# A change to a kernel

A Trainium2 kernel in raw Bass. Each change is traced through the code before it is run; then its result is given, and at the end why.

## The inputs

From the reference program:

~~~python
kernel_name = 'mk_flamingo_gated_d1_seqx_r8_0825c8'
~~~

The reference program's inputs, by name, type and shape:

~~~text
x: float32 [16, 64, 256]
ctx_1024: float32 [16, 64, 128]
g_xattn: float32 [1]
g_ffn: float32 [1]
L0_xattn_Wq: float32 [256, 2048]
L0_xattn_Wk: float32 [128, 2048]
L0_xattn_Wv: float32 [128, 2048]
L0_xattn_Wo: float32 [2048, 256]
L0_xattn_gq: float32 [128]
L0_xattn_gk: float32 [128]
L0_ffn_ln1_w: float32 [256]
L0_ffn_ln2_w: float32 [256]
L0_ffn_wq: float32 [256, 2048]
L0_ffn_wk: float32 [256, 2048]
L0_ffn_wv: float32 [256, 2048]
L0_ffn_wo: float32 [2048, 256]
L0_ffn_gate_w: float32 [16, 256]
L0_ffn_eg_w: float32 [16, 176, 256]
L0_ffn_eu_w: float32 [16, 176, 256]
L0_ffn_ed_w: float32 [16, 256, 176]
L0_ffn_sg_w: float32 [352, 256]
L0_ffn_su_w: float32 [352, 256]
L0_ffn_sd_w: float32 [256, 352]
~~~

## The kernel

This version passes the check below. Parts that the changes do not touch are left out, as marked.

~~~python
from contextlib import ExitStack
import concourse.bass as bass
from concourse import mybir
F32 = mybir.dt.float32
F32R = mybir.dt.float32r
ALU = mybir.AluOpType
ACT = mybir.ActivationFunctionType
AX = mybir.AxisListType.X
P = 128
LN_EXP = "natural_log_exp_and_others"
SEQ = 64
HALVES = 2
# ... lines 13 to 21 left out
class Unit:
    def __init__(self, plan, kind, half, offset, j=0):
        self.plan, self.kind, self.half, self.offset, self.j = plan, kind, half, offset, j
        self.count = plan.counts[kind]
        self.i = j * 2 + offset
        before = half * self.count + offset
# ... lines 28 to 31 left out
        self.first = self.static and self.i == 0
        self.last = self.static and self.i == self.count - 1
        self.very_first = self.first and half == 0
# ... lines 35 to 37 left out
        self.needs_tokens, self.tokens_number = self.first, self.stage_number + 1
# ... lines 39 to 44 left out
    def prev(self):
        if not self.first:
# ... lines 47 to 51 left out
    def done(self, back=0):
        return self.j * 2 + (self.half * self.count + self.offset + 1 - back)
# ... lines 54 to 68 left out
            body(Unit(self, kind, half, 2, j))
        for i in range(1 + 2 * looped, self.counts[kind]):
            body(Unit(self, kind, half, i))
def plan_of(heads, chunks, shared_chunks):
    pieces = {}
    def beside(kind, half, start, names, step):
        for n, name in enumerate(names.split()):
            pieces[kind, half, start + n] = (name, step)
    beside("a", 0, heads - 4, "stats norm turn", ("x", 1))
    beside("a", 1, heads - 7, "stats norm sums root scale turn", ("y", 0))
    beside("b", 0, heads - 7, "stats norm sums root scale turn", ("y", 1))
    experts = "sums root scale turn logits equals ties better ranks best weights spread"
    beside("b", 1, heads - 13, experts, ("t", 0))
    beside("m", 0, chunks - 14, experts, ("t", 1))
    beside("m", 0, chunks - 2, "blend", ("t", 0))
    beside("m", 1, chunks - shared_chunks - 1, "blend", ("t", 1))
    stages = [(kind, half) for kind in "abm" for half in range(HALVES)]
    return Plan(stages, {"a": heads, "b": heads, "m": chunks},
                {"a": heads - 2, "b": heads - 2, "m": chunks - shared_chunks - 1}, pieces)
def flamingo_layer(nc, x, ctx_t, ctx, head_a, head_b, pair_v, chunk_m, small, out, shared_units):
    TOK, D = x.shape
    H = head_a.shape[0]
# ... lines 91 to 97 stand in the diff
    NT = HT // P
    KD = D // P
    SPB = P // SEQ
    NS = HT // SEQ
    SCALE = float(P) ** -0.5
    UNITS = 2 * P // E
    GROUPS = 2
    SHARED = -(-shared_units // P)
    assert C == P and D == 2 * P and HT == 512
    AQ, AK, AV, AO = 0, D, 0, C
    A1, A2 = D + P, C + D
    B1, B2 = 2 * D, D
    PAIR = 2 * P
    MG, MU = 0, D
    M1, M2 = 2 * D, D
    SM_GQ, SM_GK, SM_LN1, SM_LN2, SM_GX, SM_GF, SM_GATE = 0, 1, 2, 4, 6, 7, 8
    SM_ID = SM_GATE + KD * E
    SM_MASK = SM_ID + P
    SM_TIE = SM_MASK + SEQ
    SM_W = SM_TIE + E * E
    with ExitStack() as stack:
        def sb(name, shape, dt=F32):
            return stack.enter_context(nc.sbuf_tensor(name, shape, dt))
        def psum(name):
            return stack.enter_context(nc.psum_tensor(name, [P, 512], F32))
        def sem(name):
            return stack.enter_context(nc.semaphore(name))
        sm = sb("sm", [P, SM_W])
        ident = sm[:, SM_ID:SM_ID + P]
        xs = sb("xs", [P, HALVES, NT, D])
        ys = sb("ys", [P, HALVES, NT, D])
        ctx_sb = sb("ctx_sb", [P, HALVES * NT, C])
        ctxt = sb("ctxt", [P, TOK])
        ctxt_hi, ctxt_lo = sb("ctxt_hi", [P, TOK], F32R), sb("ctxt_lo", [P, TOK], F32R)
        xt = sb("xt", [P, KD, HT])
# ... lines 133 to 139 stand in the diff
        gqk = sb("gqk", [P, 1])
        raw_a1 = [sb(f"raw_a1_{p}", [P, A1]) for p in range(2)]
        raw_a2 = [sb(f"raw_a2_{p}", [P, A2]) for p in range(2)]
        raw_b1 = [sb(f"raw_b1_{p}", [P, B1]) for p in range(2)]
        raw_b2 = [sb(f"raw_b2_{p}", [P, B2]) for p in range(2)]
        raw_m1 = [sb(f"raw_m1_{p}", [P, M1]) for p in range(2)]
        raw_m2 = [sb(f"raw_m2_{p}", [P, M2]) for p in range(2)]
        def halves_of(name, shape):
            return [[sb(f"{name}_{part}{p}", shape, F32R) for p in range(2)] for part in ("hi", "lo")]
        wq_hi, wq_lo = halves_of("wq", [P, D])
        wk_hi, wk_lo = halves_of("wk", [P, D])
        wo_hi, wo_lo = halves_of("wo", [P, D])
        raw_v = sb("raw_v", [P, KD * PAIR])
# ... lines 153 to 159 stand in the diff
        ln_qk, r_qk = sb("ln_qk", [P, NT, SEQ]), sb("r_qk", [P, NT, SEQ])
        sc = sb("sc", [P, NT, SEQ])
        sc_max = sb("sc_max", [P, NT])
        sc_sub = sb("sc_sub", [P, NT, SEQ])
        ex = sb("ex", [P, NT, SEQ])
        ex_sum, ex_inv = sb("ex_sum", [P, NT]), sb("ex_inv", [P, NT])
        attn = sb("attn", [P, NT, P])
        attn_t = sb("attn_t", [P, HT])
        pv_hi, pv_lo = halves_of("pv", [P, HT])
        gs, gu, hh = sb("gs", [P, HT]), sb("gu", [P, HT]), sb("hh", [P, HT])
        unit_w = [sb(f"unit_w{h}", [P, GROUPS, HT]) for h in range(HALVES)]
        bn = sb("bn", [P, NT, 6])
        mv = sb("mv", [P, NT, 2])
        ms = sb("ms", [P, NT])
        st = sb("st", [P, 8, NT])
        junk = sb("junk", [P, D])
        rt = sb("rt", [P, 6, NT, E])
        rmax = sb("rmax", [P, 4, NT])
        pair1, pair2 = sb("pair1", [P, NT, E, E]), sb("pair2", [P, NT, E, E])
        cw = sb("cw", [P, NT, E, UNITS])
        acc = [psum("acc0"), psum("acc1")]
        bank_q, bank_k, bank_v = psum("bank_q"), psum("bank_k"), psum("bank_v")
        bank_s, bank_t, bank_p = psum("bank_s"), psum("bank_t"), psum("bank_p")
        ld_small, ld_ctx = sem("ld_small"), sem("ld_ctx")
        ld_ctxt = [sem(f"ld_ctxt{h}") for h in range(HALVES)]
        ld_x = [[sem(f"ld_x{h}_{t}") for t in range(NT)] for h in range(HALVES)]
        ld_a1 = [sem(f"ld_a1_{p}") for p in range(2)]
        ld_a2 = [sem(f"ld_a2_{p}") for p in range(2)]
        ld_b1 = [sem(f"ld_b1_{p}") for p in range(2)]
        ld_b2 = [sem(f"ld_b2_{p}") for p in range(2)]
        ld_v = sem("ld_v")
        ld_m1 = [sem(f"ld_m1_{p}") for p in range(2)]
        ld_m2 = [sem(f"ld_m2_{p}") for p in range(2)]
# ... lines 193 to 199 stand in the diff
                       "pv_done pv_hi pv_lo wo_done")
        M = stage_sems("m", "wg_hi wg_lo wu_hi wu_lo wd_hi wd_lo g_done u_done silu weighted hh hh_hi hh_lo down")
        dve, act = Counter(sem("dve_step")), Counter(sem("act_step"))
        pe_tr = sem("pe_tr")
        pe_gate = sem("pe_gate")
        pe_cw = sem("pe_cw")
        tok_ready = sem("tok_ready")
        cw_ready = sem("cw_ready")
        var_ready, rough = sem("var_ready"), sem("rough")
        y_ready = sem("y_ready")
        xt_ready, xt_hi_ready, xt_lo_ready = sem("xt_ready"), sem("xt_hi_ready"), sem("xt_lo_ready")
        logits_sub, logits_exp = sem("logits_sub"), sem("logits_exp")
        unit_w_ready = sem("unit_w_ready")
        acc_free = sem("acc_free")
        setup_pool, setup_dve, setup_act = sem("setup_pool"), sem("setup_dve"), sem("setup_act")
        ctxt_hi_ready, ctxt_lo_ready = sem("ctxt_hi_ready"), sem("ctxt_lo_ready")
        down_part = sem("down_part")
        out_ready = sem("out_ready")
        def tiles(ap):
            return ap.rearrange("p (t n) -> p t n", t=NT)
        stages = {"a": A, "b": B, "m": M}
        plan = plan_of(H, CH, SHARED)
        STAGES = plan.stages
        PREP = {(step, half): n for n, (step, half) in enumerate((s_, h_) for s_ in "xyt" for h_ in range(HALVES))}
# ... lines 224 to 226 left out
        def turn_banks(u):
            return (bank_p, {"a": bank_v, "b": bank_s, "m": bank_t}[u.kind])
        def gate_bank(u):
            return (bank_q, bank_v)[u.parity]
        def up_bank(u):
            return (bank_k, bank_s)[u.parity]
        block = stack.enter_context(nc.Block())
        @block.sync
        def _(sp):
# ... lines 236 to 245 left out
            def load_v(first):
                pair = first.j + first.offset // 2
# ... lines 248 to 258 left out
            sp.dma_start(ctxt[:, 0:HT], ctx_t[:, 0:HT]).then_inc(ld_ctxt[0], 16)
# ... lines 260 to 263 left out
            sp.dma_start(ctxt[:, HT:TOK], ctx_t[:, HT:TOK]).then_inc(ld_ctxt[1], 16)
# ... lines 265 to 288 left out
            refill("a", 0, [(load_a1, (A["wq_lo"], A["wk_lo"])), (load_a2, (A["vo_done"],))])
            refill("a", 1, [(load_a1, (A["wq_lo"], A["wk_lo"]))])
            for half in range(HALVES):
                refill("b", half, [(load_b1, (B["wq_lo"], B["wk_lo"])), (load_b2, (B["wo_lo"],))])
# ... lines 293 to 300 left out
        def _(pe):
            def project(bank, w_hi, w_lo, m_hi, m_lo, chunks=KD):
                n = 0
                for k in range(chunks):
                    cols = slice(k * P, (k + 1) * P)
# ... lines 306 to 321 left out
            def output(u):
# ... lines 323 to 339 left out
                for t in range(NT):
                    tok = slice(t * P, (t + 1) * P)
                    for w, m in ((hi, w_hi), (hi, w_lo), (lo, w_hi)):
                        last = nc.tensor.matmul(acc[t // 2][:, (t % 2) * D:(t % 2 + 1) * D], w[:, tok], m,
# ... lines 344 to 347 left out
            def project_gate(u):
# ... lines 349 to 351 left out
                project(gate_bank(u), wq_hi[u.parity], wq_lo[u.parity], tokens_hi(u), tokens_lo(u)).then_inc(M["g_done"], 1)
            def project_up(u):
# ... lines 354 to 356 left out
                project(up_bank(u), wk_hi[u.parity], wk_lo[u.parity], tokens_hi(u), tokens_lo(u)).then_inc(M["u_done"], 1)
            def project_first(u):
                if u.needs_tokens:
                    pe.wait_ge(xt_lo_ready, u.tokens_number)
                if u.kind == "a":
                    pe.wait_ge(A["wq_lo"], u.done())
                    project(bank_q, wq_hi[u.parity], wq_lo[u.parity], tokens_hi(u), tokens_lo(u)).then_inc(A["q_done"], 1)
                elif u.kind == "b":
                    pe.wait_ge(B["wq_lo"], u.done())
                    project(bank_q, wq_hi[u.parity], wq_lo[u.parity], tokens_hi(u), tokens_lo(u)).then_inc(B["q_done"], 1)
# ... lines 367 to 369 left out
            def project_keys(u):
                if u.kind == "a":
                    pe.wait_ge(A["wk_lo"], u.done())
                    if u.needs_tokens:
                        pe.wait_ge(ctxt_lo_ready, u.half + 1)
                    toks = slice(u.half * HT, (u.half + 1) * HT)
                    project(bank_k, wk_hi[u.parity], wk_lo[u.parity], lambda k: ctxt_hi[:, toks], lambda k: ctxt_lo[:, toks], 1)\
                        .then_inc(A["k_done"], 1)
                elif u.kind == "b":
                    pe.wait_ge(B["wk_lo"], u.done())
                    project(bank_k, wk_hi[u.parity], wk_lo[u.parity], tokens_hi(u), tokens_lo(u)).then_inc(B["k_done"], 1)
            def project_values(first, second_tiles):
                number = first.pair_number()
                pe.wait_ge(B["wv_lo"], number)
                if second_tiles:
                    pe.wait_ge(B["vs"], number * 2 - 1)
                for b in range(NT // 2):
                    t = b + second_tiles * (NT // 2)
                    n = 0
                    for k in range(KD):
                        x_hi, x_lo = (x[first.half][:, k, t * P:(t + 1) * P] for x in (xt_hi, xt_lo))
                        cols = slice(k * PAIR, (k + 1) * PAIR)
                        for m, w in ((x_hi, wv_hi), (x_hi, wv_lo), (x_lo, wv_hi)):
                            last = nc.tensor.matmul(bank_v[:, b * PAIR:(b + 1) * PAIR], m, w[:, cols],
                                                    start=n == 0, stop=n == 3 * KD - 1)
                            n += 1
                last.then_inc(B["v_done"], 1)
            def value_out(u):
                pe.wait_ge(ld_a2[u.parity], u.loads())
                nc.tensor.matmul(bank_v[:, 0:D], raw_a2[u.parity][:, AV:AV + C], raw_a2[u.parity][:, AO:AO + D],
                                 start=True, stop=True).then_inc(A["vo_done"], 1)
# ... lines 401 to 419 stand in the diff
                pe.wait_ge(stage["qt"], u.done())
                pe.wait_ge(stage["kt"], u.done())
                if u.kind == "a":
                    pe.wait_ge(A["ln_k"], u.done())
                for b in range(NS):
                    tok = slice(b * SEQ, (b + 1) * SEQ)
                    t, s = b // SPB, b % SPB
                    last = nc.tensor.matmul(bank_s[s * SEQ:(s + 1) * SEQ, t * SEQ:(t + 1) * SEQ], qt[:, tok], kt[:, tok],
                                            start=True, stop=True)
                last.then_inc(stage["scores"], 1)
            def turn_attn(u):
                stage = stages[u.kind]
                pe.wait_ge(stage["norm_hi"], u.done())
                for t in range(NT):
                    last = nc.tensor.transpose(bank_t[:, t * P:(t + 1) * P], attn[:, t, :], ident)
                last.then_inc(stage["t_done"], 1)
            def attn_values(u):
                stage = stages[u.kind]
                if u.kind == "a" and u.very_first:
                    pe.wait_ge(ld_ctx, 16)
                pe.wait_ge(stage["attn_t"], u.done())
                if u.kind == "b" and not u.odd:
                    pe.wait_ge(B["vs"], u.pair_number() * 2)
                for t in range(NT):
                    value = ctx_sb[:, u.half * NT + t, :] if u.kind == "a" else vs[:, t, u.odd * P:(u.odd + 1) * P]
                    last = nc.tensor.matmul(bank_p[:, t * P:(t + 1) * P], value, attn_t[:, t * P:(t + 1) * P],
                                            start=True, stop=True)
                last.then_inc(stage["pv_done"], 1)
            def turn_tokens(step, banks):
                pe.wait_ge(tok_ready, PREP[step] + 1)
                for k, bank in enumerate(banks):
                    for t in range(NT):
                        last = nc.tensor.transpose(bank[:, t * P:(t + 1) * P], hn[:, t, k * P:(k + 1) * P], ident)
                last.then_inc(pe_tr, 1)
            def prepare(u):
                piece, step = piece_at(u)
                if piece in ("turn", "spread") and u.kind == "b":
                    pe.wait_ge(B["scaled"], u.done())
# ... lines 458 to 460 left out
                if piece == "logits":
                    pe.wait_ge(xt_ready, step[1] + 1)
                    pe.wait_ge(xt_lo_ready, PREP[step] + 1)
                    for t in range(NT):
                        for k in range(KD):
                            last = nc.tensor.matmul(bank_p[:, t * E:(t + 1) * E], xt[:, k, t * P:(t + 1) * P],
                                                    sm[:, SM_GATE + k * E:SM_GATE + (k + 1) * E],
                                                    start=k == 0, stop=k == KD - 1)
                    last.then_inc(pe_gate, 1)
                    return [(logits_sub, step[1] + 1)]
                if piece == "spread":
                    pe.wait_ge(cw_ready, step[1] + 1)
                    for g, bank in enumerate(turn_banks(u)):
                        experts = slice(g * E // GROUPS, (g + 1) * E // GROUPS)
                        for t in range(NT):
                            last = nc.tensor.transpose(bank[:, t * P:(t + 1) * P],
                                                       cw[:, t, experts, :].rearrange("p e n -> p (e n)"), ident)
                    last.then_inc(pe_cw, 1)
                    return [(unit_w_ready, step[1] + 1)]
                return []
            def head(u):
                prev, nxt = u.prev(), u.next()
                scores(u)
                if prev and prev.deferred:
                    attn_values(prev)
                if nxt.kind == "a":
                    project_keys(nxt)
                project_first(nxt)
                second_tiles = u.kind == "b" and not u.odd
                if second_tiles:
                    project_values(u, True)
                if u.kind == "a":
                    pe.wait_ge(A["ln_q"], u.done())
                if prev:
                    pe.wait_ge(stages[prev.kind]["pv_lo"], prev.done())
# ... lines 496 to 501 stand in the diff
                if values_of_a and not held:
                    value_out(u)
                if nxt.kind == "a":
                    norm_k(nxt)
                turn_attn(u)
                if nxt.kind == "b" and second_tiles:
                    project_keys(nxt)
                for semaphore, value in held:
                    pe.wait_ge(semaphore, value)
# ... lines 511 to 517 stand in the diff
                    attn_values(u)
                if u.first:
                    clear_acc(u)
            def chunk(u):
                prev, nxt = u.prev(), u.next()
                if u.very_first:
                    project_gate(nxt)
                    output(prev)
                    project_up(nxt)
                elif nxt:
                    project_first(nxt)
                prepare(u)
                if u.first:
                    clear_acc(u)
                output(u)
            pe.wait_ge(setup_pool, SETUP)
            for _ in range(WARM_UP):
                nc.tensor.matmul(bank_s[:], zeros[:, 0:P], zeros[:], start=True, stop=True)
            pe.wait_ge(ld_small, 16)
            start = first_unit("a", 0)
            project_keys(start)
            turn_tokens(("x", 0), (bank_p, bank_t))
            for _ in range(WARM_UP // 2):
                nc.tensor.matmul(bank_s[:], zeros[:, 0:P], zeros[:], start=True, stop=True)
# ... lines 542 to 547 stand in the diff
        def _(act_e):
            def rough_root(step):
                act_e.wait_ge(var_ready, PREP[step] + 1)
                act.link(act_e, nc.scalar.activation(st[:, 1, :], st[:, 0, :], ACT.Ln))
                nc.scalar.activation(st[:, 1, :], st[:, 1, :], ACT.Exp, scale=-0.5).then_inc(rough, 1)
            def mean_squares(source):
                for t in range(NT):
                    act.link(act_e, nc.scalar.activation(junk[:], source[:, t, :], ACT.Square, scale=float(D) ** -0.5,
                                                         accum_out=ms[:, t:t + 1]))
            def root_of_squares():
                act.link(act_e, nc.scalar.activation(st[:, 1, :], ms[:], ACT.Ln, bias=eps6[:, 0:1]))
                nc.scalar.activation(st[:, 1, :], st[:, 1, :], ACT.Exp, scale=-0.5).then_inc(rough, 1)
            def take_tokens(step, banks):
                kind, half = step
                act_e.wait_ge(pe_tr, PREP[step] + 1)
                if kind == "t" and half:
                    act_e.wait_ge(pe_gate, half)
                for k, bank in enumerate(banks):
                    def take(target):
                        if kind == "x":
                            return nc.scalar.activation(target[:, k, :], bank[:], ACT.Copy)
                        col = (SM_LN1 if kind == "y" else SM_LN2) + k
                        return nc.scalar.activation(target[:, k, :], bank[:], ACT.Identity, scale=sm[:, col:col + 1])
# ... lines 571 to 575 left out
            def prepare(u):
# ... lines 577 to 580 left out
                    if u.kind == "m":
                        act_e.preload_act_table_set(LN_EXP)
                    root_of_squares()
                if piece == "sums":
                    if step[0] == "y":
                        act_e.wait_ge(y_ready, step[1] + 1)
                    else:
                        act_e.wait_ge(acc_free, STAGES.index(("b", step[1])) * 2 + 2)
                    mean_squares(ys[:, step[1]])
                if piece == "turn":
                    take_tokens(step, turn_banks(u))
                if piece == "logits":
                    act_e.wait_ge(logits_sub, step[1] + 1)
                    nc.scalar.activation(rt[:, 1], rt[:, 0], ACT.Exp).then_inc(logits_exp, 1)
                if piece == "spread":
                    act_e.wait_ge(pe_cw, step[1] + 1)
                    for g, bank in enumerate(turn_banks(u)):
                        last = nc.scalar.activation(unit_w[step[1]][:, g, :], bank[:], ACT.Copy)
                    last.then_inc(unit_w_ready, 1)
            def square_q(u):
                act_e.wait_ge(A["q_done"], u.done())
                nc.scalar.activation(sq_q[:], bank_q[:], ACT.Square, scale=SCALE).then_inc(A["sq_q"], 1)
# ... lines 603 to 609 stand in the diff
                if u.kind == "b":
                    act_e.wait_ge(B["k_done"], u.done())
                    nc.scalar.activation(kt[:], bank_k[:], ACT.Copy).then_inc(B["kt"], 1)
            def take_v(first, second_tiles):
                act_e.wait_ge(B["v_done"], first.pair_number() * 2 - (not second_tiles))
                at = second_tiles * (NT // 2)
                nc.scalar.activation(vs[:, at:at + NT // 2, :], bank_v[:].rearrange("p (t n) -> p t n", n=PAIR),
# ... lines 617 to 623 stand in the diff
                    .then_inc(A["ln_k"], 1)
            def roots(u):
                act_e.wait_ge(A["ln_qk"], u.done())
                nc.scalar.activation(r_qk[:], ln_qk[:], ACT.Exp, scale=-0.5).then_inc(A["r_qk"], 1)
            def take_values(u):
                stage = stages[u.kind]
                act_e.wait_ge(stage["pv_done"], u.done())
                nc.scalar.activation(pv_hi[u.parity][:], bank_p[:], ACT.Copy).then_inc(stage["pv_hi"], 1)
            def gate(u):
                act_e.wait_ge(M["g_done"], u.done())
                if not u.very_first:
                    act_e.wait_ge(M["weighted"], u.done(1))
                nc.scalar.activation(gs[:], gate_bank(u)[:], ACT.Silu).then_inc(M["silu"], 1)
            def split_hidden(u):
                act_e.wait_ge(M["hh"], u.done())
                if not u.in_first_pair:
                    act_e.wait_ge(M["down"], u.done(2))
                nc.scalar.activation(pv_hi[u.parity][:], hh[:], ACT.Copy).then_inc(M["hh_hi"], 1)
            def head(u):
                stage, nxt = stages[u.kind], u.next()
                if u.prev() and u.prev().deferred:
                    take_values(u.prev())
# ... lines 646 to 669 left out
                if u.kind == "a" and u.half == 0:
                    act_e.wait_ge(A["vo_done"], u.done())
                    nc.scalar.activation(vo_hi[:, bass.ds(u.i, 1), :].squeeze(1), bank_v[:, 0:D], ACT.Copy)\
# ... lines 673 to 686 left out
            def split_up(u, user):
                act_e.wait_ge(M["u_done"] if user.kind == "m" else B["k_done"], user.done())
                act_e.wait_ge(ld_m1[u.parity], u.loads())
                nc.scalar.activation(wk_hi[u.parity][:], raw_m1[u.parity][:, MU:MU + D], ACT.Copy).then_inc(M["wu_hi"], 1)
# ... lines 691 to 704 left out
            def split_context(half):
                act_e.wait_ge(ld_ctxt[half], 16)
                toks = slice(half * HT, (half + 1) * HT)
# ... lines 708 to 713 left out
            act_e.wait_ge(setup_pool, SETUP)
# ... lines 715 to 718 left out
            take_tokens(("x", 0), (bank_p, bank_t))
# ... lines 720 to 727 left out
        def _(v):
# ... lines 729 to 743 left out
            def prepare_piece(piece, step, u=None):
# ... lines 745 to 767 left out
                if piece == "scale":
# ... lines 769 to 775 left out
                if piece == "turn":
                    for k, bank in enumerate(turn_banks(u) if u else (bank_p, bank_t)):
# ... lines 778 to 786 left out
                if piece == "logits":
                    v.wait_ge(pe_gate, half + 1)
                    logits = bank_p[:, 0:NT * E].rearrange("p (t e) -> p t e", e=E)
# ... lines 790 to 817 left out
            def split_pv(u):
                stage = stages[u.kind]
                v.wait_ge(stage["pv_hi"], u.done())
                nc.vector.tensor_tensor(pv_lo[u.parity][:], bank_p[:], pv_hi[u.parity][:], ALU.subtract).then_inc(stage["pv_lo"], 1)
            def softmax(u):
# ... lines 823 to 825 left out
                v.wait_ge(stage["scores"], u.done())
                found = tiles(bank_s[:, 0:NT * SEQ])
                if u.kind == "a":
                    nc.vector.tensor_tensor(sc[:], found, r_qk[:], ALU.mult).then_inc(A["scaled"], 1)
                else:
                    mask = sm[:, SM_MASK:SM_MASK + SEQ].unsqueeze(1).to_broadcast([P, NT, SEQ])
                    nc.vector.scalar_tensor_tensor(sc[:], found, SCALE, mask, ALU.mult, ALU.add).then_inc(B["scaled"], 1)
                v.wait_ge(stage["scaled"], u.done())
                nc.vector.tensor_reduce(sc_max[:], sc[:], AX, ALU.max).then_inc(stage["max"], 1)
                if u.prev() and u.prev().deferred:
                    split_pv(u.prev())
                v.wait_ge(stage["max"], u.done())
                nc.vector.tensor_tensor(sc_sub[:], sc[:], sc_max[:].unsqueeze(2).to_broadcast([P, NT, SEQ]),
                                        ALU.subtract).then_inc(stage["sub"], 1)
                v.wait_ge(stage["exp"], u.done())
                nc.vector.tensor_reduce(ex_sum[:], ex[:], AX, ALU.add).then_inc(stage["sum"], 1)
                v.wait_ge(stage["sum"], u.done())
                nc.vector.reciprocal(ex_inv[:], ex_sum[:]).then_inc(stage["inv"], 1)
                v.wait_ge(stage["inv"], u.done())
                for s, signal in ((0, stage["norm_lo"]), (1, stage["norm_hi"])):
                    rows = slice(s * SEQ, (s + 1) * SEQ)
                    nc.vector.tensor_tensor(attn[rows, :, s * SEQ:(s + 1) * SEQ], ex[rows],
                                            ex_inv[rows].unsqueeze(2).to_broadcast([SEQ, NT, SEQ]), ALU.mult)\
                        .then_inc(signal, 1)
            def take_q(u):
                if u.kind == "a":
                    v.wait_ge(A["sq_q"], u.done())
                    nc.vector.tensor_copy(qt[:], bank_q[:]).then_inc(A["qt"], 1)
# ... lines 854 to 859 stand in the diff
                if u.kind == "a":
                    v.wait_ge(ld_a1[u.parity], u.loads())
                    nc.vector.tensor_copy(wq_hi[u.parity][:], raw_a1[u.parity][:, AQ:AQ + D]).then_inc(A["wq_hi"], 1)
                elif u.kind == "b":
                    v.wait_ge(ld_b1[u.parity], u.loads())
                    nc.vector.tensor_copy(wq_hi[u.parity][:], raw_b1[u.parity][:, 0:D]).then_inc(B["wq_hi"], 1)
                else:
                    v.wait_ge(ld_m1[u.parity], u.loads())
                    nc.vector.tensor_copy(wq_hi[u.parity][:], raw_m1[u.parity][:, MG:MG + D]).then_inc(M["wg_hi"], 1)
            def split_second(u, user):
                if user:
                    v.wait_ge(M["u_done"] if user.kind == "m" else stages[user.kind]["k_done"], user.done())
                if u.kind == "a":
                    nc.vector.tensor_copy(wk_hi[u.parity][:, 0:P], raw_a1[u.parity][:, AK:AK + P]).then_inc(A["wk_hi"], 1)
                elif u.kind == "b":
                    nc.vector.tensor_copy(wk_hi[u.parity][:], raw_b1[u.parity][:, D:2 * D]).then_inc(B["wk_hi"], 1)
            def split_values(first):
                number = first.pair_number()
                if not first.very_first:
                    v.wait_ge(B["v_done"], (number - 1) * 2)
                v.wait_ge(ld_v, number * 16)
                nc.vector.tensor_copy(wv_hi[:], raw_v[:]).then_inc(B["wv_hi"], 1)
# ... lines 882 to 886 left out
            def weigh_gate(u):
                if u.needs_tokens:
                    v.wait_ge(unit_w_ready, u.half + 1)
                if u.static and u.i >= CH - SHARED:
                    weights = ones[:].to_broadcast([P, HT])
# ... lines 892 to 904 left out
            def read_acc(last):
# ... lines 906 to 908 left out
                for b in range(2):
                    two = slice(2 * b, 2 * b + 2)
                    part = acc[b][:].rearrange("p (t d) -> p t d", d=D)
                    if kind == "m" and b == 0:
                        v.wait_ge(down_part, half + 1)
                    if kind == "m" and b == 1:
                        v.wait_ge(M["down"], last.done())
                    if kind == "b":
                        add = nc.vector.tensor_tensor(ys[:, half, two], part, ys[:, half, two], ALU.add)
                    else:
                        gate = tg[:, 0:1] if kind == "a" else tg[:, 1:2]
                        add = nc.vector.scalar_tensor_tensor(xs[:, half, two], part, gate, xs[:, half, two],
                                                             ALU.mult, ALU.add)
                    add.then_inc(out_ready if kind == "m" else acc_free, 1)
                if kind != "m":
                    v.wait_ge(acc_free, STAGES.index((kind, half)) * 2 + 2)
            def head(u):
                prev, nxt = u.prev(), u.next()
                after = nxt.next()
                softmax(u)
                turning = piece_at(u)[0] == "turn"
# ... lines 930 to 935 stand in the diff
                if nxt.kind == "m":
                    weigh_gate(nxt)
                    multiply_up(nxt)
                if u.first and prev:
                    read_acc(prev)
                if not turning:
                    prepare_piece(*piece_at(u), u)
                if u.kind == "b":
                    split_out(u)
                if u.kind == "a" and u.half == 0:
                    v.wait_ge(A["vo_hi"], u.done())
                    this = bass.ds(u.i, 1)
                    nc.vector.tensor_tensor(vo_lo[:, this, :].squeeze(1), bank_v[:, 0:D], vo_hi[:, this, :].squeeze(1),
                                            ALU.subtract).then_inc(A["vo_lo"], 1)
                if after.kind == "b" and not after.odd:
                    split_values(after)
                if not u.deferred:
                    split_pv(u)
            def chunk(u):
                nxt = u.next()
                after = nxt.next() if nxt else None
# ... lines 957 to 962 left out
                with_scalar = piece_at(u)[0] in ("turn", "logits", "spread")
                if not with_scalar:
                    prepare_piece(*piece_at(u), u)
                if nxt:
                    weigh_gate(nxt)
                    multiply_up(nxt)
                if nxt:
                    split_hidden(nxt)
                if with_scalar:
                    prepare_piece(*piece_at(u), u)
                if u.last:
                    read_acc(u)
            prepare_piece("stats", ("x", 0))
            v.wait_ge(ld_small, 16)
            v.wait_ge(setup_pool, SETUP)
            nc.vector.scalar_tensor_tensor(gqk[:], sm[:, SM_GQ:SM_GQ + 1], SCALE, sm[:, SM_GK:SM_GK + 1],
                                           ALU.mult, ALU.mult).then_inc(setup_dve, 1)
            start = first_unit("a", 0)
            split_first(start, None)
            split_second(start, None)
            v.wait_ge(setup_act, 1)
# ... lines 984 to 989 stand in the diff
                run_units(v, kind, half, chunk if kind == "m" else head)
        @block.gpsimd
        def _(pool):
            def rest(lo, raw, hi, signal):
                nc.gpsimd.tensor_tensor(lo, raw, hi, ALU.subtract).then_inc(signal, 1)
            def split_first(u):
                if u.kind == "a":
                    pool.wait_ge(A["wq_hi"], u.done())
                    rest(wq_lo[u.parity][:], raw_a1[u.parity][:, AQ:AQ + D], wq_hi[u.parity][:], A["wq_lo"])
                elif u.kind == "b":
                    pool.wait_ge(B["wq_hi"], u.done())
                    rest(wq_lo[u.parity][:], raw_b1[u.parity][:, 0:D], wq_hi[u.parity][:], B["wq_lo"])
                else:
                    pool.wait_ge(M["wg_hi"], u.done())
                    rest(wq_lo[u.parity][:], raw_m1[u.parity][:, MG:MG + D], wq_hi[u.parity][:], M["wg_lo"])
            def split_second(u):
                if u.kind == "a":
                    pool.wait_ge(A["wk_hi"], u.done())
                    rest(wk_lo[u.parity][:, 0:P], raw_a1[u.parity][:, AK:AK + P], wk_hi[u.parity][:, 0:P], A["wk_lo"])
                elif u.kind == "b":
                    pool.wait_ge(B["wk_hi"], u.done())
                    rest(wk_lo[u.parity][:], raw_b1[u.parity][:, D:2 * D], wk_hi[u.parity][:], B["wk_lo"])
                else:
                    pool.wait_ge(M["wu_hi"], u.done())
                    rest(wk_lo[u.parity][:], raw_m1[u.parity][:, MU:MU + D], wk_hi[u.parity][:], M["wu_lo"])
            def split_values(first):
                pool.wait_ge(B["wv_hi"], first.pair_number())
                rest(wv_lo[:], raw_v[:], wv_hi[:], B["wv_lo"])
            def split_out(u):
                if u.kind == "b":
                    pool.wait_ge(B["wo_hi"], u.done())
                    rest(wo_lo[u.parity][:], raw_b2[u.parity][:], wo_hi[u.parity][:], B["wo_lo"])
# ... lines 1022 to 1031 stand in the diff
                nc.gpsimd.tensor_tensor(ln_qk[:], ln_k[:], ln_q[:].unsqueeze(2).to_broadcast([P, NT, SEQ]), ALU.add)\
                    .then_inc(A["ln_qk"], 1)
# ... lines 1034 to 1040 stand in the diff
                    add_logs(nxt)
                if u.kind == "b":
                    split_out(u)
                if after.kind == "b" and not after.odd:
                    split_values(after)
            def chunk(u):
                nxt = u.next()
                after = nxt.next() if nxt else None
                if u.very_first:
                    split_out(u)
                if after:
                    split_first(after)
                    split_second(after)
                if nxt:
                    split_out(nxt)
            nc.gpsimd.memset(zeros[:].bitcast(F32), 0.0).then_inc(setup_pool, 1)
            nc.gpsimd.memset(ones[:], 1.0).then_inc(setup_pool, 1)
# ... lines 1058 to 1067 stand in the diff
                rest(ctxt_lo[:, toks], ctxt[:, toks], ctxt_hi[:, toks], ctxt_lo_ready)
            start = first_unit("a", 0)
# ... lines 1070 to 1076 stand in the diff
            split_context(1)
            for kind, half in STAGES:
                run_units(pool, kind, half, chunk if kind == "m" else head)
_INS = ["x", "ctx_t", "ctx", "head_a", "head_b", "pair_v", "chunk_m", "small"]
def lay_out(i, np):
    a = {k: np.asarray(v) for k, v in i.items()}
    f = np.float32
    x = a["x"].reshape(-1, a["x"].shape[-1])
    D = x.shape[1]
    ctx = a["ctx_1024"].reshape(x.shape[0], -1)
    C = ctx.shape[1]
    K = D // P
    def in_heads(w, chunks):
        h = w.shape[1] // P
        return w.reshape(chunks, P, h, P).transpose(2, 1, 0, 3).reshape(h, P, chunks * P)
    def out_heads(w):
        return w.reshape(-1, P, w.shape[1])
    wv_t = a["L0_xattn_Wv"].reshape(C, -1, P).transpose(1, 2, 0)
    head_a = np.concatenate([in_heads(a["L0_xattn_Wq"], K), in_heads(a["L0_xattn_Wk"], 1), wv_t,
                             out_heads(a["L0_xattn_Wo"])], axis=2)
    head_b = np.concatenate([in_heads(a["L0_ffn_wq"], K), in_heads(a["L0_ffn_wk"], K),
                             out_heads(a["L0_ffn_wo"])], axis=2)
    wv = a["L0_ffn_wv"]
    pair_v = wv.reshape(K, P, -1, 2 * P).transpose(2, 1, 0, 3).reshape(-1, P, K * 2 * P)
    E, I, _ = a["L0_ffn_eg_w"].shape
    units = 2 * P // E
    def in_chunks(experts, shared):
        e = experts.reshape(2, E // 2, I // units, units, D).transpose(2, 0, 1, 3, 4).reshape(E * I, D)
        pad = np.zeros((-shared.shape[0] % P, D), f)
# ... lines 1106 to 1109 left out
    chunk_m = np.concatenate([in_heads(gate.T, K), in_heads(up.T, K), down.reshape(-1, P, D)], axis=2)
    query, key = np.arange(P)[:, None] % SEQ, np.arange(SEQ)[None]
    mask = np.where(key <= query, f(0), f(-1e30)).astype(f)
    tie = np.tril(np.ones((E, E), f), -1).reshape(1, -1)
# ... lines 1114 to 1118 left out
        np.eye(P, dtype=f), mask, np.broadcast_to(tie, (P, E * E))], axis=1)
# ... lines 1120 to 1131 left out
~~~

## The check

Each version is built for the chip and then run in the instruction-level simulator with its race detector on. The run must end, and the outputs must be finite and agree with the reference within bounds. A version can fail by a data race, a semaphore race, a deadlock, NaN or inf, wrong values, a read of memory that it has not written, or a refusal by the build. The simulator fills memory that was never written with NaN and refuses most reads of bytes that still belong to an earlier tile.

## Change 1, to the kernel above

~~~diff
--- before.py
+++ after.py
@@ -91,7 +91,8 @@
     C = ctx.shape[1]
     CH = chunk_m.shape[0]
     E = 16
-    SETUP = 8
+    SETUP = 6
+    GROUP = 32
     TOP = 6
     WARM_UP = 20
     HT = TOK // HALVES
@@ -133,7 +134,7 @@
         xt_hi = [sb(f"xt_hi{h}", [P, KD, HT], F32R) for h in range(HALVES)]
         xt_lo = [sb(f"xt_lo{h}", [P, KD, HT], F32R) for h in range(HALVES)]
         hn = sb("hn", [P, NT, D])
-        ones, ones_of = sb("ones", [P, 1]), sb("ones_of", [P, SPB, P], F32R)
+        ones, ones_w = sb("ones", [P, 1]), sb("ones_w", [P, SEQ])
         zeros = sb("zeros", [P, 512], F32R)
         eps5, eps6 = sb("eps5", [P, 1]), sb("eps6", [P, 1])
         tg = sb("tg", [P, 2])
@@ -153,7 +154,7 @@
         wv_hi, wv_lo = sb("wv_hi", [P, KD * PAIR], F32R), sb("wv_lo", [P, KD * PAIR], F32R)
         vo_hi, vo_lo = sb("vo_hi", [P, H, D], F32R), sb("vo_lo", [P, H, D], F32R)
         sq_q, sq_k = sb("sq_q", [P, HT]), sb("sq_k", [P, HT])
-        sq_k_hi, sq_k_lo = sb("sq_k_hi", [P, HT], F32R), sb("sq_k_lo", [P, HT], F32R)
+        rows_q = sb("rows_q", [P, P])
         qt, kt = sb("qt", [P, HT]), sb("kt", [P, HT])
         vs = sb("vs", [P, NT, PAIR])
         ln_k, ln_q = sb("ln_k", [P, NT, SEQ]), sb("ln_q", [P, NT])
@@ -193,7 +194,7 @@
         st_out = sem("st_out")
         def stage_sems(tag, names):
             return {n: sem(f"{tag}_{n}") for n in names.split()}
-        A = stage_sems("a", "wq_hi wq_lo wk_hi wk_lo q_done k_done sq_q sq_k sq_k_hi sq_k_lo qt kt scores scaled max "
+        A = stage_sems("a", "wq_hi wq_lo wk_hi wk_lo q_done k_done sq_q sq_k rows_done rows qt kt scores scaled max "
                        "sub exp sum inv norm_lo norm_hi t_done attn_t vo_done vo_hi vo_lo ssk_done ssq_done ln_q "
                        "ln_k ln_qk r_qk pv_done pv_hi pv_lo wo_done")
         B = stage_sems("b", "wq_hi wq_lo wk_hi wk_lo wv_hi wv_lo wo_hi wo_lo q_done k_done v_done qt kt vs scores scaled max sub exp sum inv norm_lo norm_hi t_done attn_t "
@@ -401,19 +402,21 @@
             def norm_q(u):
                 pe.wait_ge(A["sq_q"], u.done())
                 for t in range(NT):
-                    last = nc.tensor.matmul(bank_v[:, D + t:D + t + 1], sq_q[:, t * P:(t + 1) * P], ones[:],
+                    rows = slice(t * GROUP, (t + 1) * GROUP)
+                    last = nc.tensor.matmul(bank_v[rows, D:D + P], ones_w[:, 0:GROUP], sq_q[:, t * P:(t + 1) * P],
                                             start=True, stop=True)
-                last.then_inc(A["ssq_done"], 1)
+                last.then_inc(A["rows_done"], 1)
+            def turn_q(u):
+                pe.wait_ge(A["rows"], u.done())
+                nc.tensor.transpose(bank_v[:, D + P:D + 2 * P], rows_q[:], ident).then_inc(A["ssq_done"], 1)
             def norm_k(u):
-                pe.wait_ge(A["sq_k_lo"], u.done())
+                pe.wait_ge(A["sq_k"], u.done())
                 if not u.very_first:
                     pe.wait_ge(A["scaled"], u.done(1))
                 for s in range(SPB):
-                    for part, square in enumerate((sq_k_hi, sq_k_lo)):
-                        keys = square[:].rearrange("p (t s k) -> p t s k", s=SPB, k=SEQ)[:, :, s, :]
-                        first, final = s + part == 0, s + part == SPB
-                        last = nc.tensor.matmul(bank_s[:, NT * SEQ:2 * NT * SEQ], ones_of[:, s, :], keys,
-                                                start=first, stop=final)
+                    keys = sq_k[:].rearrange("p (t s k) -> p t s k", s=SPB, k=SEQ)[:, :, s, :]
+                    last = nc.tensor.matmul(bank_s[s * SEQ:(s + 1) * SEQ, NT * SEQ:2 * NT * SEQ], ones_w[:], keys,
+                                            start=True, stop=True)
                 last.then_inc(A["ssk_done"], 1)
             def scores(u):
                 stage = stages[u.kind]
@@ -496,6 +499,8 @@
                 held = prepare(u)
                 if prev:
                     output(prev)
+                if nxt.kind == "a":
+                    norm_q(nxt)
                 if nxt.kind == "b" and not second_tiles:
                     project_keys(nxt)
                 values_of_a = u.kind == "a" and u.half == 0
@@ -511,7 +516,7 @@
                 if values_of_a and held:
                     value_out(u)
                 if nxt.kind == "a":
-                    norm_q(nxt)
+                    turn_q(nxt)
                 if nxt.kind == "b" and not second_tiles:
                     project_values(nxt, False)
                 if not u.deferred:
@@ -542,6 +547,7 @@
             project_first(start)
             norm_q(start)
             norm_k(start)
+            turn_q(start)
             for kind, half in STAGES:
                 run_units(pe, kind, half, chunk if kind == "m" else head)
         @block.scalar
@@ -603,7 +609,6 @@
             def square_k(u):
                 act_e.wait_ge(A["k_done"], u.done())
                 nc.scalar.activation(sq_k[:], bank_k[:], ACT.Square, scale=SCALE).then_inc(A["sq_k"], 1)
-                nc.scalar.activation(sq_k_hi[:], bank_k[:], ACT.Square, scale=SCALE).then_inc(A["sq_k_hi"], 1)
             def take_k(u):
                 if u.kind == "a":
                     nc.scalar.activation(kt[:], bank_k[:], ACT.Identity, scale=gqk[:, 0:1]).then_inc(A["kt"], 1)
@@ -617,7 +622,8 @@
                                      ACT.Copy).then_inc(B["vs"], 1)
             def log_q(u):
                 act_e.wait_ge(A["ssq_done"], u.done())
-                nc.scalar.activation(ln_q[:], bank_v[:, D:D + NT], ACT.Ln, bias=eps5[:, 0:1]).then_inc(A["ln_q"], 1)
+                sums = bank_v[:, D + P:D + 2 * P].rearrange("p (t c) -> p t c", c=GROUP)[:, :, 0]
+                nc.scalar.activation(ln_q[:], sums, ACT.Ln, bias=eps5[:, 0:1]).then_inc(A["ln_q"], 1)
             def log_k(u):
                 act_e.wait_ge(A["ssk_done"], u.done())
                 nc.scalar.activation(ln_k[:], tiles(bank_s[:, NT * SEQ:2 * NT * SEQ]), ACT.Ln, bias=eps5[:, 0:1])\
@@ -854,6 +860,9 @@
                 if u.kind == "b":
                     v.wait_ge(B["q_done"], u.done())
                     nc.vector.tensor_copy(qt[:], bank_q[:]).then_inc(B["qt"], 1)
+            def take_rows(u):
+                v.wait_ge(A["rows_done"], u.done())
+                nc.vector.tensor_copy(rows_q[:], bank_v[:, D:D + P]).then_inc(A["rows"], 1)
             def split_first(u, user):
                 if user:
                     v.wait_ge(M["g_done"] if user.kind == "m" else stages[user.kind]["q_done"], user.done())
@@ -930,6 +939,8 @@
                 if turning:
                     prepare_piece(*piece_at(u), u)
                 take_q(nxt)
+                if nxt.kind == "a":
+                    take_rows(nxt)
                 split_first(after, u)
                 if after.kind != "m":
                     split_second(after, u)
@@ -984,6 +995,7 @@
             prepare_piece("norm", ("x", 0))
             prepare_piece("turn", ("x", 0))
             take_q(start)
+            take_rows(start)
             split_first(start.next(), None)
             split_second(start.next(), None)
             for kind, half in STAGES:
@@ -1022,10 +1034,6 @@
                 else:
                     pool.wait_ge(M["wd_hi"], u.done())
                     rest(wo_lo[u.parity][:], raw_m2[u.parity][:], wo_hi[u.parity][:], M["wd_lo"])
-            def split_squares(u):
-                if u.kind == "a":
-                    pool.wait_ge(A["sq_k_hi"], u.done())
-                    rest(sq_k_lo[:], sq_k[:], sq_k_hi[:], A["sq_k_lo"])
             def add_logs(u):
                 pool.wait_ge(A["ln_k"], u.done())
                 pool.wait_ge(A["ln_q"], u.done())
@@ -1034,7 +1042,6 @@
             def head(u):
                 nxt = u.next()
                 after = nxt.next()
-                split_squares(nxt)
                 split_first(after)
                 split_second(after)
                 if nxt.kind == "a":
@@ -1058,10 +1065,7 @@
             nc.gpsimd.memset(attn[:], 0.0).then_inc(setup_pool, 1)
             nc.gpsimd.memset(eps5[:], 1e-5).then_inc(setup_pool, 1)
             nc.gpsimd.memset(eps6[:], 1e-6).then_inc(setup_pool, 1)
-            nc.gpsimd.memset(ones_of[:].bitcast(F32), 0.0).then_inc(setup_pool, 1)
-            pool.wait_ge(setup_pool, SETUP - SPB)
-            for s in range(SPB):
-                nc.gpsimd.memset(ones_of[:, s, s * SEQ:(s + 1) * SEQ].bitcast(F32), 1.0).then_inc(setup_pool, 1)
+            nc.gpsimd.memset(ones_w[:], 1.0).then_inc(setup_pool, 1)
             def split_context(half):
                 pool.wait_ge(ctxt_hi_ready, half + 1)
                 toks = slice(half * HT, (half + 1) * HT)
@@ -1070,7 +1074,6 @@
             split_first(start)
             split_second(start)
             split_context(0)
-            split_squares(start)
             split_first(start.next())
             split_second(start.next())
             add_logs(start)
~~~

### Trace

1. Hunks in order.
- SETUP goes 8 to 6; GROUP = 32 is new.
- SBUF: `ones_of` is replaced by `ones_w` [128,64]; `sq_k_hi`/`sq_k_lo` by `rows_q` [128,128].
- Semaphores: `sq_k_hi`, `sq_k_lo` leave; `rows_done`, `rows` come.
- PE `norm_q` writes bank_v[32t:32t+32, 256:384]; new `turn_q` writes bank_v[:, 384:512]; `norm_k` writes bank_s[64s:64s+64, 256:512] with one fp32 matmul per s.
- PE head: `norm_q(nxt)` moves up, directly behind `output(prev)`; `turn_q(nxt)` takes its old place. The start sequence gains `turn_q(start)`.
- ACT: `square_k` loses its second activation; `log_q` reads a strided view of bank_v[:, 384:512].
- DVE: `take_rows` copies bank_v[:, 256:384] to `rows_q`, after `take_q`, in the head and at the start.
- Pool: `split_squares` and its calls go; the memsets of `ones_of` become one of `ones_w`.

2. Does the SETUP count match? The increments are zeros, ones, attn, eps5, eps6, ones_w: six. The old ones were those five plus one zero memset and SPB = 2 ones memsets, eight. PE waits for `SETUP` before any use of `ones_w`, so its first read is ordered and written.

3. Is the arithmetic of norm_q right? lhsT is `ones_w[:, 0:32]` (K=128, M=32), rhs is `sq_q[:, t*P:(t+1)*P]` (N=128). For t=0 rows 0-31 hold the sums of tokens 0-127; t=1 rows 32-63; t=3 rows 96-127. Each output starts at 0/32/64/96, the column tile positions the Trainium skill allows in its TensorE page. All 128 rows and 128 columns are written, so `rows_q` is full. The transpose gives out[token, 32t+r], and `rearrange(... c=GROUP)[:, :, 0]` picks columns 0, 32, 64, 96: [128,4], matching `ln_q`. Each start=True clears only its own quadrant's bits, and nothing in bank_v is midway through accumulation there when the kind is a. Values are right if nothing disturbs them.

4. norm_k: s=0 writes rows 0-63, s=1 rows 64-127, each [64, 4*64=256] from a [p, t, k] view. The old form summed zero-padded ones columns into the same rows. Equal result, each a single matmul with start and stop. Operands are both fp32, output 256 fp32 in one bank. Legal.

5. Do the removed Pool steps leave a wait behind? `pe.wait_ge(A["sq_k_lo"])` became `A["sq_k"]`, which ACT still increments once per unit. No printed line waits on sq_k_hi or sq_k_lo any more. For the reuse of `sq_k`: ACT waits k_done(nxt), incremented by project_keys(nxt), which PE issues after norm_k(u) from the preceding head. Matmuls complete in program order, so norm_k has finished reading. `sq_q` is the same through q_done.

6. `rows_q` reuse: take_rows(nxt) waits rows_done(nxt), which follows turn_q(u) on PE; its read of `rows_q` is over. The counts rise once per a unit: start gives 1, the next gives 2, and so on, equal to done().

7. Is there a circular wait? DVE in head u: softmax(u), take_q(nxt), take_rows(nxt). PE reaches norm_q(nxt) before turn_attn(u), needing sq_q(nxt) from ACT. rows_done(nxt) then also needs the `ln_q` wait and prepare(u), and output(prev), whose inputs belong to the earlier unit. turn_q(nxt) waits `rows`, which needs DVE past softmax. PE has issued scores(u) already. No cycle in the printed lines. ACT's head order (lines 646 to 669) is left out.

8. Who else holds bank_v when norm_q(nxt) now runs? `turn_banks(u)` for kind "a" is `(bank_p, bank_v)`. The plan places `beside("a", 0, heads - 4, "stats norm turn", ...)`: turn at index heads-2, and for half 1 start heads-7 with turn sixth, index heads-2 again. At that unit nxt is heads-1, kind a, so the branch `if nxt.kind == "a": norm_q(nxt)` is taken.

9. PE trip at u = heads-2: `held = prepare(u)` issues turn_tokens, whose second bank gets `bank[:, t*P:(t+1)*P]` for t=0..3, all 512 columns of bank_v; then pe_tr increments. Next is output(prev), then norm_q(nxt), writing columns 256:384, the transposed tokens of tile t=2, k=1. The waits `for semaphore, value in held: pe.wait_ge(...)` come only after turn_attn. Before the change norm_q stood behind them. value_out shows the same need: `if values_of_a and not held` issues early, `and held` issues late.

10. Does another wait cover it? norm_q waits `A["sq_q"]` at nxt.done(), an ACT increment that needs q_done(nxt); PE issued project_first(nxt) before prepare(u). The readers of the turned tokens are ACT (`take_tokens(step, turn_banks(u))`) and DVE (`prepare_piece`, `for k, bank in enumerate(turn_banks(u) ...)`). Even if ACT's hidden order puts take_tokens before square_q, DVE's turn stands behind all of softmax(u), and no printed wait of PE before norm_q names a DVE step of this head. The wait on norm_hi is in turn_attn, later. Lines 323 to 339 of output(prev) are left out, but they serve the previous unit. So PE overwrites bank_v[:, 256:384] with no order against DVE's read of it.

11. A second place: with nothing held in half 0, norm_q(nxt) increments rows_done and value_out(u) follows after a wait on ld_a2 only. It writes bank_v[:, 0:256] while DVE's take_rows reads bank_v[:, 256:384]. The PSUM page says such accesses by two engines to one bank and quadrant collide, even at disjoint columns. That is another unordered pair, if the detector judges by bank. turn_q against ACT's read of bank_v[:, 0:D] for vo_hi would be of the same sort, unless ACT's left-out order puts log_q(nxt) before that read, and the old norm_q had that exposure too, so this place is weaker evidence.

12. Other uses: bank_v in project_values needs nxt kind b, where no norm_q is issued. log_q reads 384:512 after ssq_done; the following turn_tokens or norm_q on PE comes after scores(u), whose `ln_k` wait comes from ACT, and PE's `A["ln_q"]` wait precedes prepare(u). That closes it.

13. Weighing: arithmetic, counts and memset coverage hold. The moved norm_q passes in front of the held waits and overwrites turned tokens that DVE, and perhaps ACT, still have to read, at heads-2 in both halves. The race detector should report it before any value comparison; wrong token values would be the later symptom. The bank sharing of step 11 points to the same class. The forecast is a data race on bank_v.

Verdict before the run: it fails with a data race (chance of passing: 7 in 100).

### Result

The version failed with a data race.

~~~text
PsumBankConflict: PSUM bank conflict (core 0): DVE READ(bank_v) and the earlier PE WRITE(bank_v) both use PSUM bank 4, partitions 0-31, and nothing orders them: the earlier instruction is PE instruction #76 and engine DVE is only synchronized with PE instructions through #75.
Prior Instruction I-441 :  PE Matmult wait:S[ld_a2_0]>=16 out=[dt.float32@bank_v_set:[[512, 128], [1, 256]]] in=[dt.float32@raw_a2_0_set+128:[[384, 128], [1, 256]], dt.float32@raw_a2_0_set:[[384, 128], [1, 128]]] start_tensor_calc=True stop_tensor_calc=True tile_size=(128, 128) tile_position=(0, 0)  update:S[a_vo_done]++1
Current Instruction I-5241 : DVE TensorCopy wait:S[a_rows_done]>=2 out=[dt.float32@rows_q_set:[[128, 128], [1, 128]]] in=[dt.float32@bank_v_set+256:[[512, 128], [1, 128]]]  update:S[a_rows]++1
~~~

## Trying a fix

Step 11 found this: `I-441` is `value_out`, PE #76, behind the `norm_q` whose `a_rows_done>=2` releases `I-5241`, `take_rows`; DVE knows PE only through #75. The write must precede that signal. Steps 8 to 10 name a second place: `norm_q` must follow the `held` waits.

~~~diff
--- before.py
+++ after.py
@@ -500,6 +500,4 @@
                 if prev:
                     output(prev)
-                if nxt.kind == "a":
-                    norm_q(nxt)
                 if nxt.kind == "b" and not second_tiles:
                     project_keys(nxt)
@@ -507,4 +505,6 @@
                 if values_of_a and not held:
                     value_out(u)
+                if nxt.kind == "a" and not held:
+                    norm_q(nxt)
                 if nxt.kind == "a":
                     norm_k(nxt)
@@ -516,4 +516,6 @@
                 if values_of_a and held:
                     value_out(u)
+                if nxt.kind == "a" and held:
+                    norm_q(nxt)
                 if nxt.kind == "a":
                     turn_q(nxt)
~~~

`rows_done` now covers `value_out`, and `turn_q` waits for `rows`, so PE leaves `bank_v` alone during the copy. With `held` filled, the turned tokens are read first. Each a unit still gets one `norm_q`, so counts stay. The remaining risk is ScalarE's left-out order: its `vo_hi` read likely follows `log_q(nxt)`, as the passing version needed for its own late `norm_q`; otherwise `turn_q` would conflict with it. A pass is more likely than not. Chance of passing: 82 in 100.

The patched version passed the check.

The run confirms the reported pair is ordered; the patched version was not run on a chip. It is a cure: `value_out` precedes the signal, at the price that `take_rows` also waits for `ld_a2`. "The write must precede that signal" is too strong: another bank, or a wait for `rows`, also orders them. The held-wait edits had no run alone and, like the forecast's ScalarE order, lean on left-out lines.

## Why change 1 failed

The rule that decides the case is order by bank and quadrant rather than by address; it is in the message and on the Trainium skill's PSUM page. Before the change `norm_q` stood behind both calls of `value_out`, and DVE had no `take_rows` to read its result.

A chip could be harmed: the PSUM page reports PSUM_COLLISION and wrong data for a TensorE write beside a VectorE read in one bank and quadrant, disjoint columns included. Whether they overlap depends on timing, not run.

The trace in hindsight. Step 11 holds the reported pair, but as a side finding. Steps 8 to 10, the turned tokens at heads-2, were ranked as the main cause.

Step 13 is false in its ranking, "The race detector should report it before any value comparison", with "it" being the pair at heads-2. The reported read belongs to the first head.

Step 10 is too broad in "no printed wait of PE before norm_q names a DVE step of this head": PE waits there for `pv_lo` of `prev`, which DVE's `softmax(u)` raises through `split_pv(u.prev())` when `prev` is deferred. That step still comes before DVE's turn piece, so this wait does not order the read of the turned tokens.

Step 11's doubt, "if the detector judges by bank", is settled: it does. Its "the old norm_q had that exposure too" is not borne out: the kernel before the change passed this detector, so an order likely stands there, in ACT lines left out.

The pair of steps 8 to 10 was not reached before the first report; it also leans on left-out lines of `output` and `prepare`. The patched version does not have it: `norm_q` with tokens held is issued behind the held waits.

To carry over. When a matmul result gains a VectorE or ScalarE reader or its matmul moves earlier, list the PE writes to the same PSUM bank and quadrant issued behind the signalling matmul, whatever their columns, and find for each the wait that holds it until the read is over, or the wait that puts the read behind it. Begin with the first unit.
